# A change to a kernel

A Trainium2 kernel in raw Bass. Each change is traced through the code before it is run; then its result is given, and at the end why.

## The inputs

From the reference program:

~~~python
kernel_name = 'mk_vit_tower_postln_d1_tok_img256_r4_55465c'
~~~

The reference program's inputs, by name, type and shape:

~~~text
x: float32 [4, 1, 1024, 64]
L0_tok_d_gamma_batched: float32 [1024, 1024]
L0_tok_Wq: float32 [64, 64]
L0_tok_bq: float32 [64]
L0_tok_Wk: float32 [64, 64]
L0_tok_bk: float32 [64]
L0_tok_Wv: float32 [64, 64]
L0_tok_bv: float32 [64]
L0_tok_Wo: float32 [64, 64]
L0_tok_bo: float32 [64]
L0_tok_prelu_a: float32 []
L0_attn_W_in: float32 [64, 256]
L0_attn_b_in: float32 [256]
L0_attn_W_conv: float32 [128, 128]
L0_attn_b_conv: float32 [128]
L0_attn_A_log: float32 [128, 16]
L0_attn_W_bc: float32 [128, 32]
L0_attn_b_bc: float32 [32]
L0_attn_W_dt: float32 [128, 128]
L0_attn_b_dt: float32 [128]
L0_attn_W_out: float32 [128, 64]
L0_attn_b_out: float32 [64]
L0_ffn_route_id: int32 [64]
L0_ffn_Wi: float32 [128, 64]
L0_ffn_bi: float32 [128]
L0_ffn_Wr: float32 [2, 16, 128, 128]
L0_ffn_br: float32 [2, 16, 128]
L0_ffn_Ws: float32 [2, 1, 128, 128]
L0_ffn_bs: float32 [2, 1, 128]
L0_ffn_Wo: float32 [64, 128]
L0_ffn_bo: float32 [64]
~~~

## The kernel

This version passes the check below. Parts that the changes do not touch are left out, as marked.

~~~python
from collections import namedtuple
from contextlib import ExitStack
import concourse.bass as bass
from concourse import mybir
F32 = mybir.dt.float32
BF16 = mybir.dt.bfloat16
I32 = mybir.dt.int32
ALU = mybir.AluOpType
ACT = mybir.ActivationFunctionType
AX = mybir.AxisListType
P = 128
IMAGES = 4
T = 1024
D = 64
INNER = 128
STATES = 16
HID = 128
EXPERTS = 16
LAYERS = 2
HALF = T // 2
TILES = T // P
GROUPS = 64
GROUPS_IMG = GROUPS // IMAGES
GROUP = T // GROUPS_IMG
STEPS = STATES
EPS = 1e-5
SPLIT = (IMAGES - 1,)
Job = namedtuple("Job", "image state first halves at")
JOBS = []
for _b in range(IMAGES):
    for _first in (0, HALF) if _b in SPLIT else (0,):
        for _s in range(STATES):
            _halves = 1 if _b in SPLIT else 2
            JOBS.append(Job(_b, _s, _first, _halves, JOBS[-1].at + JOBS[-1].halves if JOBS else 0))
# ... lines 35 to 41 stand in the diff
SIDE_BC, SIDE_Q, SIDE_K0, SIDE_V, SIDE_K1 = range(5)
SIDE_USES = 5
SIDE_AT = {11: SIDE_Q, 12: SIDE_K0, 13: SIDE_V, 14: SIDE_K1}
USE_YT, USE_OUT1, USE_VAR1, USE_F0, USE_L1, USE_L2, USE_OUT2, USE_VAR2, USE_ROWS = 0, 2, 3, 4, 6, 8, 10, 11, 12
TAIL_USES = 13
TAIL_SETUP = 3
EARLY, LATE = 0, 1
RESIDUAL, REST, WHOLE = range(3)
# ... lines 50 to 56 left out
ACT_TAIL = {4: USE_OUT1, 5: USE_VAR1, 6: USE_F0, 7: USE_F0 + 1, 14: USE_OUT2, 15: USE_VAR2, 17: USE_ROWS}
DVE_TAIL = {2: USE_YT, 3: USE_YT + 1, 6: USE_VAR1, 8: USE_L1, 11: USE_L1 + 1, 12: USE_L2, 13: USE_L2 + 1, 16: USE_VAR2}
TAIL_FROM = {
    USE_OUT1: (USE_YT, USE_YT + 1), USE_L1: (USE_F0,), USE_L1 + 1: (USE_F0 + 1,), USE_L2: (USE_L1,),
    USE_L2 + 1: (USE_L1 + 1,), USE_OUT2: (USE_L2, USE_L2 + 1),
}
# ... lines 63 to 71 stand in the diff
BIAS_ROWS = 96
BIAS_STEPS = 6
PACK = [
    ("w_q", D), ("w_k", P), ("wvb", P), ("wo_tok", D), ("w_main_t", 2 * D), ("w_conv", INNER), ("b_main", 1),
    ("b_conv", 1), ("bo_tok", 1), ("prelu_a", 1), ("eps", 1), ("a_log", STATES),
    ("ident", P), ("w_gate", INNER), ("b_gate", 1), ("w_bc", 2 * STATES), ("b_bc", 1),
    ("w_dt", INNER), ("b_dt", 1), ("w_out_t", INNER), ("b_out", 1), ("w_i", HID), ("b_i", 1),
# ... lines 79 to 86 left out
def vit_layer(nc, xT, gammaT, packed, routed_w, route, out):
    with ExitStack() as ctx:
# ... lines 89 to 97 left out
        group_w = sb("group_w", [P, GROUPS_IMG, LAYERS, HID])
# ... lines 99 to 106 left out
        onehot = sb("onehot", [BIAS_ROWS, GROUPS], BF16)
        bias_w = sb("bias_w", [BIAS_ROWS, LAYERS * HID], BF16)
        route_ok = sb("route_ok", [1, 2, GROUPS])
        route_x = sb("route_x", [1, GROUPS], I32)
        w_out_c = sb("w_out_c", [P, D])
        w_o_c = sb("w_o_c", [P, D])
# ... lines 113 to 131 left out
        y_t = sb("y_t", [P, T])
        ln_x = sb("ln_x", [P, HALF])
        ln_q = sb("ln_q", [P, HALF])
        h1T = sb("h1T", [P, HALF])
        ln_y = sb("ln_y", [P, HALF])
        res = sb("res", [P, HALF])
        f = sb("f", [P, T])
        yg = f
# ... lines 140 to 145 left out
        acc_y = ps("acc_y", [P, T])
        slot = ps("decay", [P, T])
        work = ps("work", [P, T])
        acc_r = ps("acc_r", [P, HALF])
        tail = ps("tail", [P, HALF])
        bc_dram = nc.dram_tensor("bc_dram", (IMAGES, 2 * STATES, T), F32, kind="Internal").ap()
        def const(name, rows=P, row0=0):
            at, cols = PACK_AT[name]
            return pack[row0:row0 + rows, at:at + cols]
        ident = const("ident")
# ... lines 156 to 167 left out
        s_rt = sem("route_steps")
# ... lines 169 to 171 left out
        s_gw = [sem(f"group_weights_loaded_{g}") for g in range(2)]
        work_full = sem("work_full")
        work_read = sem("work_read")
        tail_full = sem("tail_full")
        tail_read = sem("tail_read")
# ... lines 177 to 180 left out
        half_y_read = [sem(f"y_of_half_{g}_read") for g in range(2)]
# ... lines 182 to 185 left out
        half_out = [sem(f"normed_of_half_{g}_ready") for g in range(2)]
# ... lines 187 to 196 left out
        s_bias = sem("biases_split")
# ... lines 198 to 209 left out
        scan_done = sem("half_scans_done")
        c_loaded = [sem(f"c_row_loaded_{i}") for i in range(3)]
        hc_ready = sem("halves_of_hc_ready")
        hc_used = sem("halves_of_hc_used")
        y_read = sem("y_read")
        ln_sq = sem("ln_squared")
        ln_log = sem("ln_log_steps")
        ln_out = sem("ln_out")
        rows_ready = sem("rows_ready")
        stored = sem("out_stored")
        PHASES = range(-1, IMAGES + 2)
        def parts(p, n):
            k = STEPS * p + n
            if 0 <= p < IMAGES and p in SPLIT:
                return [(2 * k, 2 * k + 1), (2 * k + 1, 2 * k + 2)]
            return [(2 * k, 2 * k + 2)]
        def last_steps(p, n, i):
# ... lines 227 to 235 stand in the diff
            head = p + 1 if p + 1 < IMAGES else None
            following = p + 2 if p + 2 < IMAGES else None
            return head, following, STEPS * p + n
        def scanned(k):
            return 0 <= k < STEPS * IMAGES
# ... lines 241 to 276 left out
        def gate_at(b):
            if b == 0:
                return slot, slot_full, slot_read, 8
            return work, work_full, work_read, work_use(b, 18)
        def dt_use(b):
            return work_use(b, 10 if b == 0 else 20)
# ... lines 283 to 293 stand in the diff
            _, full, _, before = tail_at(b, use)
            return full, before + 1
        def tail_taken(b, use):
            _, _, read, before = tail_at(b, use)
            return read, before + 1
        block = ctx.enter_context(nc.Block())
        @block.sync
        def _(sp):
            sp.dma_start(x_in[0:D, :], xT[0]).then_inc(s_x, 16)
            sp.dma_start(gam[:, 0, :], gammaT[0:P, :]).then_inc(s_gam[0], 16)
            for j in range(1, TILES):
                sp.dma_start(gam[:, j, :], gammaT[j * P:(j + 1) * P, :]).then_inc(s_gam[j], 16)
            sp.dma_start(expert_w[:, :, 0:EXPERTS, :], routed_w).then_inc(s_rw, 16)
            sp.wait_ge(first_full, 4)
            sp.dma_start(x_in[0:D, :], xT[1]).then_inc(s_x, 16)
            def rows(k, row0):
# ... lines 310 to 312 left out
                first, s = HALF * (n // TILES), 2 * (n % TILES)
# ... lines 314 to 317 left out
            def load_c(k):
                if k >= 3:
                    sp.wait_ge(hc_ready, 2 * (k - 2))
                sp.dma_start(into(c_row, k), rows(k, STATES)).then_inc(c_loaded[k % 3], 16)
            def load_b(k):
                b, n = k // STEPS, k % STEPS
                if n == 0:
                    sp.wait_ge(bc_stored, 64 * (b + 1))
                if k >= 3:
                    for q in begun(2 * (k - 3), 2 * (k - 2)):
                        sp.wait_ge(*ub_made(q))
                sp.dma_start(into(b_row, k), rows(k, 0)).then_inc(b_loaded[k % 3], 16)
# ... lines 330 to 333 left out
            def load_group(b, g):
                if b >= 1:
                    sp.wait_ge(*tail_filled(b - 1, USE_L2 + g // 8))
                sp.dma_start(group_w[:, g, :, :].unsqueeze(2), expert_w[:, :, bass.ds(chosen[g], 1), :])\
                    .then_inc(s_gw[g // 8], 16)
            def load_late_group(g):
# ... lines 340 to 345 stand in the diff
                    if head is not None and n == 11:
                        sp.wait_ge(side_read, side_use(head, SIDE_BC) + 1)
                        for i in range(4):
                            sp.dma_start(bc_dram[head, :, i * 256:(i + 1) * 256], bc[32 * i:32 * i + 32, :])\
# ... lines 350 to 354 left out
                    if n == STEPS - 1 and p + 3 < IMAGES:
                        if head == 0:
                            sp.wait_ge(next_full, 4)
                        else:
                            sp.wait_ge(side_full, side_use(head, SIDE_K1) + 1)
                        sp.dma_start(x_in[0:D, :], xT[p + 3]).then_inc(s_x, 16)
# ... lines 361 to 363 left out
                    if 0 <= p < ALONE and 4 <= n < 12:
                        if p == 0 and n == 4:
                            sp.wait_ge(s_rt, 6)
                            sp.wait_ge(s_cw, 3)
                        for g in (2 * n - 8, 2 * n - 7):
                            look_up_group(p, g)
# ... lines 370 to 383 stand in the diff
                    first = g * HALF + i * HALF // 2
                    sp.dma_start(out[ALONE, first:first + HALF // 2, :].rearrange("(c t) d -> t c d", t=P),
                                 half_res[g].rearrange("p (c i d) -> p i c d", d=D, i=2)[:, i, :, :]).then_inc(stored, 16)
            sp.wait_ge(stored, 32 * ALONE + 64)
        @block.tensor
        def _(pe):
# ... lines 390 to 393 left out
            nc.tensor.matmul(tail[:, 0:D], const("wvb", D), const("wo_tok", D), start=True, stop=True)\
                .then_inc(tail_full, 1)
            def folded_weights():
                pe.wait_ge(tail_read, 1)
                nc.tensor.matmul(tail[:, 192:192 + INNER], const("w_main_t"), const("w_conv"), start=True, stop=True)
                nc.tensor.matmul(tail[:, 320:321], const("w_conv"), const("b_main"), start=True, stop=True)\
                    .then_inc(tail_full, 1)
            def keep_warm(bank, times):
                for _ in range(times):
                    nc.tensor.matmul(bank[:, 0:2 * INNER], gam[:, 0, 0:P], gam[:, 0, 0:2 * INNER], start=True, stop=True)
            def keys(i, bank):
                return nc.tensor.matmul(bank, const("w_k"), x_in[:, i * HALF:(i + 1) * HALF], start=True, stop=True)
            def queries(bank):
                for i in range(2):
                    mm = nc.tensor.matmul(bank[D * i:D * i + D, :], const("w_q"), x_in[:, i * HALF:(i + 1) * HALF],
                                          start=True, stop=True)
                return mm
            def values(bank):
                for c in range(TILES):
                    mm = nc.tensor.matmul(bank[:, c * D:(c + 1) * D], x_in[:, c * P:(c + 1) * P], wvo[:, :],
# ... lines 414 to 434 left out
            def side_projection(b, use):
                pe.wait_ge(side_read, side_use(b, use))
                if use == SIDE_Q:
                    pe.wait_ge(s_x, 16 * (b + 2))
                    mm = queries(acc_r)
                elif use == SIDE_V:
                    mm = values(acc_r)
                else:
                    mm = keys(use == SIDE_K1, acc_r[:, :])
# ... lines 444 to 458 left out
            def retention(b, j):
# ... lines 460 to 465 left out
                for i in range(2):
                    mm = nc.tensor.matmul(acc_r[D * i:D * i + D, :], v_sb[:, j, :],
# ... lines 468 to 486 left out
            def from_xc(b):
                pe.wait_ge(work_read, conv_use(b) + 2)
                for i in range(4):
                    mm = nc.tensor.matmul(acc_r[32 * i:32 * i + 32, 0:256], const("w_bc"),
# ... lines 491 to 497 left out
            def states_out(q):
# ... lines 499 to 503 left out
                if job.state == 0 and job.image:
                    pe.wait_ge(y_read, job.image)
                for c in range(job.halves * TILES // 2):
                    at, to = job.at % 6 * HALF + c * P, job.first + c * P
                    mm = nc.tensor.matmul(acc_y[:, to:to + P], hc[:, at:at + P], ident,
                                          start=(job.state == 0 and c % 4 == 0), stop=(job.state == STATES - 1),
                                          is_transpose=True, skip_group_check=True)
                mm.then_inc(hc_used, job.halves)
            def begin_tail(b, use):
                _, _, read, before = tail_at(b, use)
                pe.wait_ge(read, before)
            def residual(b, use):
                begin_tail(b, use)
                source = hT[:, b % 2, :] if use == USE_OUT1 else h1T[:, :]
                nc.tensor.matmul(tail_at(b, use)[0], const("centre"), source, start=True, stop=False,
# ... lines 519 to 576 stand in the diff
                                     skip_group_check=True)
            def half_layer(g, layer, i, bank, columns):
                if layer == 0:
                    pe.wait_ge(s_lw[g], 16 * 8)
                pe.wait_ge(half_f_ready[g][i], F_IN if layer == 0 else F_L1)
                first = GROUPS_IMG * ALONE + 8 * g + 4 * i
# ... lines 583 to 586 left out
                for e in range(4):
                    at = columns.start + e * GROUP
                    mm = nc.tensor.matmul(bank[:, at:at + GROUP], late_w[:, 8 * g + 4 * i + e, layer, :],
                                          half_f[g][:, (4 * i + e) * GROUP:(4 * i + e + 1) * GROUP],
                                          start=False, stop=True, skip_group_check=True)
                mm.then_inc(half_full[g], 1)
            def half_tail(g, part):
                bank_a, bank_b, bank_c = half_banks(g)
# ... lines 595 to 604 stand in the diff
                            at = g * HALF + i * HALF // 2 + c * P
                            mm = nc.tensor.transpose(bank[:, c * P:(c + 1) * P], y_t[:, at:at + P], ident)
                        mm.then_inc(full, 1)
                if part == "out1":
                    for i in range(2):
                        pe.wait_ge(half_f_ready[g][i], F_YG)
                        mm = nc.tensor.matmul(bank_c[D * i:D * i + D, chunk(0)], w_out_c[:, :], half_f[g][:, chunk(i)],
                                              start=False, stop=True, skip_group_check=True)
                    mm.then_inc(full, 1)
                if part == "var1":
                    pe.wait_ge(half_sq[g], 1)
                    nc.tensor.matmul(bank_a[:, chunk(0)], const("average"), half_q[g], start=True, stop=True)\
                        .then_inc(full, 1)
                if part == "f":
                    pe.wait_ge(half_out[g], 1)
                    for i, bank in enumerate((bank_a, bank_b)):
                        nc.tensor.matmul(bank[:, chunk(0)], const("w_i", D, D * i), half_h1[g][D * i:D * i + D, :],
                                         start=True, stop=True).then_inc(full, 1)
                if part == "layer1":
                    half_layer(g, 0, 0, bank_a, chunk(0))
                    half_layer(g, 0, 1, bank_b, chunk(0))
                    nc.tensor.matmul(bank_c[:, chunk(0)], const("centre"), half_h1[g], start=True, stop=False,
                                     skip_group_check=True)
# ... lines 628 to 630 left out
                if part == "out2":
                    for i in range(2):
                        pe.wait_ge(half_f_ready[g][i], F_L2)
                        mm = nc.tensor.matmul(bank_c[D * i:D * i + D, chunk(0)], w_o_c[:, :], half_f[g][:, chunk(i)],
# ... lines 635 to 638 left out
                    nc.tensor.matmul(bank_b[:, chunk(0)], const("average"), half_q[g], start=True, stop=True)\
                        .then_inc(full, 1)
                if part == "rows":
                    pe.wait_ge(half_out[g], 2)
                    for c in range(TILES // 4):
                        mm = nc.tensor.transpose(bank_a[:, c * P:(c + 1) * P], half_y[g][:, c * P:(c + 1) * P], ident)
                    mm.then_inc(full, 1)
            def centred_weights():
# ... lines 647 to 652 left out
                mm = nc.tensor.matmul(tail[:, 257:258], const("centre"), const("b_o"), start=True, stop=True)
                mm.then_inc(tail_full, 1)
# ... lines 655 to 658 left out
            for p in range(-1, IMAGES):
                for n in range(STEPS):
                    head, following, k = step_of(p, n)
                    for b, m in last_steps(p, n, 0):
                        last_part(b, m, EARLY)
                    if head is not None and n + 1 < TILES:
                        scores(head, n + 1)
# ... lines 666 to 681 stand in the diff
                                half_tail(0, HALF_PE[2 * n + i])
                    if head is not None and n == 9:
                        conv_product(head)
                    if head is not None and n == 10:
# ... lines 686 to 692 left out
                    if p != ALONE:
                        for b, m in last_steps(p, n, 0):
                            last_part(b, m, LATE)
                    if head is not None and n == 9:
                        gate_product(head)
                    if p == -1 and n == 8:
# ... lines 699 to 727 stand in the diff
        def _(act):
            act.dma_start(pack[:, 0:PACK_FIRST], packed[:, 0:PACK_FIRST]).then_inc(s_pack, 16)
            act.dma_start(pack[:, PACK_FIRST:], packed[:, PACK_FIRST:]).then_inc(s_pack2, 16)
            act.preload_act_table_set("natural_log_exp_and_others")
            act.dma_start(route_i[:, :], route.partition_broadcast(BIAS_ROWS)).then_inc(s_route, 16)
            act.wait_ge(s_pack, 16)
            nc.scalar.activation(neg_a[:, :], const("a_log"), ACT.Exp).then_inc(s_ea, 1)
            at = PACK_AT["bo_tok"][0]
            nc.scalar.activation(neg_ba[:, :], pack[:, at:at + 2], ACT.Copy, scale=-1.0).then_inc(s_neg, 1)
            def decay_exp(q, target, columns):
                job = JOBS[q]
                if job.state == 0 and job.first == 0:
                    act.wait_ge(delta_ready, 2 * job.image + 2)
# ... lines 741 to 750 left out
            def fill_slot(q):
# ... lines 752 to 757 left out
                for at, halves in ((job.at, 1), (job.at + 1, 1)) if in_halves else ((job.at, job.halves),):
                    if at + halves > 2:
                        act.wait_ge(scan_done, at + halves - 2)
                    first = job.first + (at - job.at) * HALF
# ... lines 762 to 809 left out
            def gates(b):
                pair, full, read, before = gate_at(b)
                if b >= 2:
                    act.wait_ge(*tail_taken(b - 2, USE_YT + 1))
                for i in range(2):
                    at = slice(i * HALF, (i + 1) * HALF)
                    act.wait_ge(full, before + i + 1)
                    nc.scalar.activation(gate[:, b % 2, at], pair[:, at], ACT.Silu, bias=const("b_gate")).then_inc(read, 1)
            def softplus_parts(b):
                if b >= 2:
                    act.wait_ge(decay_ready, 2 * STEPS * (b - 1))
                    act.wait_ge(u_ready, b - 1)
                for i in range(2):
                    act.wait_ge(work_full, dt_use(b) + i + 1)
                    at = slice(i * HALF, (i + 1) * HALF)
                    nc.scalar.activation(delta[:, b % 2, at], work[:, at], ACT.Abs, bias=const("b_dt")).then_inc(sp_step, 1)
                    nc.scalar.activation(work[:, at], work[:, at], ACT.Relu, bias=const("b_dt")).then_inc(sp_step, 1)
            def softplus_curve(b):
                act.wait_ge(sp_step, 6 * b + 4)
# ... lines 829 to 842 stand in the diff
                    if count:
                        act.wait_ge(ln_out, count)
                    bias = b_c[:, 0:1] if use == USE_OUT1 else b_c[:, 1:2]
                    nc.scalar.activation(ln_q[:, :], bank[:, :], ACT.Square, bias=bias).then_inc(ln_sq, 1)
                    nc.scalar.activation(ln_x[:, :], bank[:, :], ACT.Identity, bias=bias)\
                        .then_inc(tail_taken(b, use)[0], 1)
                if use in (USE_VAR1, USE_VAR2):
                    count = 2 * b + (use == USE_VAR2)
                    act.wait_ge(*tail_filled(b, use))
                    nc.scalar.activation(bank[:, :], bank[:, :], ACT.Ln, bias=const("eps")).then_inc(ln_log, 1)
                    act.wait_ge(ln_log, 2 * count + 1)
                    nc.scalar.activation(bank[:, :], bank[:, :], ACT.Exp, scale=-0.5).then_inc(ln_log, 1)
                if use == USE_ROWS:
                    act.wait_ge(*tail_filled(b, use))
                    if b:
                        act.wait_ge(stored, 32 * b)
                    nc.scalar.activation(res[:, :], bank[:, :], ACT.Copy).then_inc(rows_ready, 1)
                    act.wait_ge(rows_ready, b + 1)
                    act.sem_inc(tail_taken(b, use)[0], 1)
                if use in RELUS:
                    i = (use - USE_L1) % 2
                    act.wait_ge(*tail_filled(b, use))
                    nc.scalar.activation(f[:, i * HALF:(i + 1) * HALF], bank[:, :], ACT.Relu)\
                        .then_inc(tail_taken(b, use)[0], 1)
                if use in (USE_F0, USE_F0 + 1):
                    i = use - USE_F0
                    act.wait_ge(*tail_filled(b, use))
                    nc.scalar.activation(f[:, i * HALF:(i + 1) * HALF], bank[:, :], ACT.Relu, bias=const("b_i"))\
                        .then_inc(tail_taken(b, use)[0], 1)
            def half_tail(g, part):
                bank_a, bank_b, bank_c = half_banks(g)
                full = half_full[g]
                if part == "y":
                    act.wait_ge(hc_used, 2 * STEPS * ALONE + STATES * (g + 1))
                    if g == 0:
                        act.wait_ge(*tail_filled(ALONE - 1, USE_YT + 1))
                    for i in range(2):
                        columns = slice(g * HALF + i * HALF // 2, g * HALF + (i + 1) * HALF // 2)
                        nc.scalar.activation(y_t[:, columns], acc_y[:, columns], ACT.Copy).then_inc(half_y_read[g], 1)
                if part in ("square1", "square2"):
                    second = part == "square2"
                    act.wait_ge(full, FULL_OUT2 if second else FULL_OUT1)
                    nc.scalar.activation(half_q[g], bank_c[:, chunk(0)], ACT.Square, bias=b_c[:, second:second + 1])\
                        .then_inc(half_sq[g], 1)
                    if second:
                        act.wait_ge(half_out[g], 1)
                    nc.scalar.activation(half_x[g], bank_c[:, chunk(0)], ACT.Identity, bias=b_c[:, second:second + 1])\
                        .then_inc(half_x_ready[g], 1)
                if part in ("log1", "log2"):
                    second = part == "log2"
                    bank = bank_b if second else bank_a
                    act.wait_ge(full, FULL_VAR2 if second else FULL_VAR1)
                    nc.scalar.activation(bank[:, chunk(0)], bank[:, chunk(0)], ACT.Ln, bias=const("eps"))\
                        .then_inc(half_log[g], 1)
                    act.wait_ge(half_log[g], 3 if second else 1)
                    nc.scalar.activation(bank[:, chunk(0)], bank[:, chunk(0)], ACT.Exp, scale=-0.5)\
                        .then_inc(half_log[g], 1)
                if part == "f":
                    for i, bank in enumerate((bank_a, bank_b)):
                        if g == 0 or i == 0:
                            act.wait_ge(full, FULL_F + i)
                            nc.scalar.activation(half_f[g][:, chunk(i)], bank[:, chunk(0)], ACT.Relu, bias=const("b_i"))\
                                .then_inc(half_f_ready[g][i], 1)
                if part in ("layer1", "layer2"):
                    second = part == "layer2"
                    for i, bank in enumerate((bank_a, bank_b)):
                        if g == 0 or i == 1:
                            act.wait_ge(full, (FULL_L2 if second else FULL_L1) + i)
                            nc.scalar.activation(half_f[g][:, chunk(i)], bank[:, chunk(second)], ACT.Relu)\
                                .then_inc(half_f_ready[g][i], 1)
                if part == "rows":
                    act.wait_ge(full, FULL_ROWS)
                    nc.scalar.activation(half_res[g], bank_a[:, chunk(0)], ACT.Copy).then_inc(half_rows[g], 1)
            first_evictions()
            for p in PHASES:
                for n in range(STEPS):
# ... lines 919 to 921 left out
                    for i, (start, end) in enumerate(parts(p, n)):
# ... lines 923 to 938 left out
                        if i == 0 and following is not None and head > 0 and n in SIDE_AT:
                            side_eviction(head, SIDE_AT[n])
                        for q in ended(start, end):
                            if JOBS[q].halves == 1 and JOBS[q].first == 0:
# ... lines 943 to 958 stand in the diff
                half_tail(1, "layer2")
                half_tail(1, "square2")
                half_tail(1, "log2")
                half_tail(1, "rows")
# ... lines 963 to 1008 left out
        def _(dve):
# ... lines 1010 to 1116 left out
            def weight_scores(b, j):
# ... lines 1118 to 1124 left out
                if TILES * b + j >= 2:
                    dve.wait_ge(gv_done, TILES * b + j - 1)
# ... lines 1127 to 1134 left out
            def step_sizes(b):
                dve.wait_ge(sp_step, 6 * b + 6)
                for i in range(2):
                    at = slice(i * HALF, (i + 1) * HALF)
                    nc.vector.tensor_tensor(delta[:, b % 2, at], work[:, at], delta[:, b % 2, at], ALU.add)\
                        .then_inc(delta_ready, 1)
                dve.wait_ge(delta_ready, 2 * b + 2)
                dve.sem_inc(work_read, 2)
            def inputs(b):
# ... lines 1144 to 1151 stand in the diff
                    _, _, read, before = gate_at(b)
# ... lines 1153 to 1159 stand in the diff
                        .then_inc(tail_taken(b, use)[0], 1)
                if use in (USE_VAR1, USE_VAR2):
                    count = 2 * b + (use == USE_VAR2)
                    dve.wait_ge(ln_log, 2 * count + 2)
                    if use == USE_VAR1 and b:
                        dve.wait_ge(*tail_filled(b - 1, USE_OUT2))
                    if use == USE_VAR2 and b:
                        dve.wait_ge(*tail_filled(b - 1, USE_ROWS))
                    nc.vector.tensor_tensor(h1T[:, :] if use == USE_VAR1 else ln_y[:, :], ln_x[:, :], bank[:, :],
                                            ALU.mult).then_inc(ln_out, 1)
                    dve.wait_ge(ln_out, count + 1)
                    dve.sem_inc(tail_taken(b, use)[0], 1)
            def half_tail(g, part):
                bank_a, bank_b, bank_c = half_banks(g)
                full = half_full[g]
                if part == "y":
                    for i, bank in enumerate((bank_a, bank_b)):
                        dve.wait_ge(full, FULL_Y + i)
                        at = g * HALF + i * HALF // 2
                        nc.vector.tensor_tensor(half_f[g][:, chunk(i)], gate[:, ALONE % 2, at:at + HALF // 2],
                                                bank[:, chunk(0)], ALU.mult).then_inc(half_f_ready[g][i], 1)
                if part in ("var1", "var2"):
                    second = part == "var2"
                    bank = bank_b if second else bank_a
                    dve.wait_ge(half_log[g], 4 if second else 2)
                    dve.wait_ge(half_x_ready[g], 1 + second)
                    nc.vector.tensor_tensor((half_y if second else half_h1)[g], half_x[g], bank[:, chunk(0)], ALU.mult)\
                        .then_inc(half_out[g], 1)
                if part == "f":
                    dve.wait_ge(full, FULL_F + 1)
                    nc.vector.tensor_scalar(half_f[g][:, chunk(1)], bank_b[:, chunk(0)], const("b_i"), 0.0, ALU.add, ALU.max)\
                        .then_inc(half_f_ready[g][1], 1)
                if part in ("layer1", "layer2"):
                    second = part == "layer2"
                    dve.wait_ge(full, FULL_L2 if second else FULL_L1)
                    nc.vector.tensor_scalar(half_f[g][:, chunk(0)], bank_a[:, chunk(second)], 0.0, None, ALU.max)\
                        .then_inc(half_f_ready[g][0], 1)
            for p in PHASES:
                for n in range(STEPS):
# ... lines 1199 to 1205 left out
                    for i, (start, end) in enumerate(parts(p, n)):
                        for q in ended(start, end):
                            if q:
                                scan_job(q)
# ... lines 1210 to 1215 stand in the diff
                        prelu(head)
                    if head == 0 and n == 11:
                        next_evictions((0, 1, 2))
                    if head is not None and n == 12:
                        step_sizes(head)
                    if head is not None and n == 13:
# ... lines 1222 to 1224 left out
                    if p != ALONE:
                        for b, m in last_steps(p, n, 0):
                            last_part(b, m)
                    if p == -1 and n == 8:
                        routes()
                        centred_weights()
                        split_biases()
# ... lines 1232 to 1237 stand in the diff
                half_tail(1, "layer2")
                half_tail(1, "var2")
            end_of_program()
# ... lines 1241 to 1286 left out
    for layer in range(LAYERS):
# ... lines 1288 to 1309 left out
~~~

## The check

Each version is built for the chip and then run in the instruction-level simulator with its race detector on. The run must end, and the outputs must be finite and agree with the reference within bounds. A version can fail by a data race, a semaphore race, a deadlock, NaN or inf, wrong values, a read of memory that it has not written, or a refusal by the build. The simulator fills memory that was never written with NaN and refuses most reads of bytes that still belong to an earlier tile.

## Change 1, to the kernel above

~~~diff
--- before.py
+++ after.py
@@ -35,7 +35,7 @@
 TOTAL = 2 * STATES * IMAGES
 JOB_OF = {job.at + i: q for q, job in enumerate(JOBS) for i in range(job.halves)}
 VECTOR_JOBS = [q for q, job in enumerate(JOBS)
-               if job.state in ((0, 4, 8, 10, 14) if job.image not in SPLIT else range(0, STATES, 2))]
+               if job.state in ((0, 4, 8, 10, 14) if job.image not in SPLIT else (0, 2, 4, 5, 7, 9, 11, 13, 15))]
 GPSIMD_JOBS = [q for q in range(len(JOBS)) if q not in VECTOR_JOBS]
 LAST_JOB = len(JOBS) - 1
 FIRST_WORK_USES, WORK_USES = 12, 22
@@ -63,9 +63,23 @@
 ALONE = IMAGES - 1
 LAST_STEPS = 19
 RELUS = (USE_L1, USE_L1 + 1, USE_L2, USE_L2 + 1)
-HALF_PE = {20: "y", 21: "out1", 22: "var1", 24: "f", 25: "layer1", 27: "layer2", 28: "out2", 29: "var2", 31: "rows"}
-HALF_ACT = {20: "y", 22: "square1", 23: "log1", 24: "f", 26: "layer1", 28: "layer2", 29: "square2", 30: "log2", 31: "rows"}
-HALF_DVE = {21: "y", 23: "var1", 30: "var2"}
+BESIDE = ALONE - 1
+BESIDE_TAIL = (USE_YT, USE_OUT1, USE_F0, USE_L1, USE_L2, USE_OUT2, USE_VAR2, USE_ROWS)
+BESIDE_WORK = (USE_YT + 1, USE_VAR1, USE_F0 + 1, USE_L1 + 1, USE_L2 + 1)
+BESIDE_PE = {
+    5: (USE_YT, USE_YT + 1), 7: (USE_OUT1,), 9: (USE_VAR1,), 12: (USE_F0, USE_F0 + 1), 14: (USE_L1,), 15: (USE_L1 + 1,),
+    16: (USE_L2,), 17: (USE_L2 + 1,), 19: (USE_OUT2,), 21: (USE_VAR2,), 24: (USE_ROWS,),
+}
+BESIDE_Y = 3
+BESIDE_ACT = {
+    7: (USE_OUT1,), 9: (USE_VAR1,), 12: (USE_F0, USE_F0 + 1), 14: (USE_L1,), 15: (USE_L1 + 1,), 16: (USE_L2,),
+    17: (USE_L2 + 1,), 19: (USE_OUT2,), 21: (USE_VAR2,), 24: (USE_ROWS,),
+}
+BESIDE_DVE = {5: (USE_YT,), 6: (USE_YT + 1,), 11: (USE_VAR1,), 23: (USE_VAR2,)}
+BESIDE_STORE = 13
+HALF_PE = {21: "y", 22: "out1", 24: "var1", 27: "f", 29: "layer1", 31: "layer2"}
+HALF_ACT = {19: "y", 22: "square1", 24: "log1", 27: "f", 29: "layer1", 31: "layer2"}
+HALF_DVE = {21: "y", 26: "var1"}
 FULL_Y, FULL_OUT1, FULL_VAR1, FULL_F, FULL_L1, FULL_L2, FULL_OUT2, FULL_VAR2, FULL_ROWS = 1, 3, 4, 5, 7, 9, 11, 12, 13
 F_YG, F_IN, F_L1, F_L2 = 1, 2, 3, 4
 WARM_FROM, WARM_TO = 2, 20
@@ -227,9 +241,7 @@
             steps = []
             if i == 0 and 0 <= p - 2 < ALONE - 1 and n + STEPS < LAST_STEPS:
                 steps.append((p - 2, n + STEPS))
-            if p == ALONE:
-                steps += [(p - 1, m) for m in range(LAST_STEPS) if 2 + 8 * m // 5 == 2 * n + i]
-            elif i == 0 and 0 <= p - 1 < ALONE:
+            if i == 0 and 0 <= p - 1 < BESIDE:
                 steps.append((p - 1, n))
             return steps
         def step_of(p, n):
@@ -283,11 +295,16 @@
         def side_use(b, use):
             return use if b == 0 else 1 + SIDE_USES * (b - 1) + use
         def tail_at(b, use):
+            if b == BESIDE and use in BESIDE_WORK:
+                return (work[:, 0:HALF], work_full, work_read,
+                        FIRST_WORK_USES + WORK_USES * ALONE + BESIDE_WORK.index(use))
+            if b == BESIDE:
+                return tail[:, :], tail_full, tail_read, TAIL_SETUP + TAIL_USES * b + BESIDE_TAIL.index(use)
             return tail[:, :], tail_full, tail_read, TAIL_SETUP + TAIL_USES * b + use
         def half_banks(g):
             if g == 0:
                 return work[:, 0:HALF], work[:, HALF:T], acc_r[:, :]
-            return slot[:, HALF:T], tail[:, :], work[:, HALF:T]
+            return slot[:, HALF:T], tail[:, :], slot[:, 0:HALF]
         def chunk(i):
             return slice(i * HALF // 2, (i + 1) * HALF // 2)
         def tail_filled(b, use):
@@ -340,6 +357,11 @@
                 sp.wait_ge(work_read, work_use(ALONE, 2 * TILES))
                 sp.dma_start(late_w[:, g, :, :].unsqueeze(2), expert_w[:, :, bass.ds(chosen[g], 1), :])\
                     .then_inc(s_lw[g // 8], 16)
+            def store_rows(b):
+                sp.wait_ge(rows_ready, b + 1)
+                for g in range(2):
+                    sp.dma_start(out[b, g * HALF:(g + 1) * HALF, :].rearrange("(c t) d -> t c d", t=P),
+                                 res[:, :].rearrange("p (c i d) -> p i c d", d=D, i=2)[:, g, :, :]).then_inc(stored, 16)
             for p in PHASES:
                 for n in range(STEPS):
                     head, following, k = step_of(p, n)
@@ -370,14 +392,11 @@
                     if 0 <= p < ALONE and n >= 12:
                         for g in range(4 * n - 48, 4 * n - 44):
                             load_group(p, g)
-                    for i in range(len(parts(p, n))):
-                        for b, m in last_steps(p, n, i):
-                            if m == LAST_STEPS - 1:
-                                sp.wait_ge(rows_ready, b + 1)
-                                for g in range(2):
-                                    sp.dma_start(out[b, g * HALF:(g + 1) * HALF, :].rearrange("(c t) d -> t c d", t=P),
-                                                 res[:, :].rearrange("p (c i d) -> p i c d", d=D, i=2)[:, g, :, :])\
-                                        .then_inc(stored, 16)
+                    for b, m in last_steps(p, n, 0):
+                        if m == LAST_STEPS - 1:
+                            store_rows(b)
+                    if p == ALONE and n == BESIDE_STORE:
+                        store_rows(BESIDE)
             for g in range(2):
                 sp.wait_ge(half_rows[g], 1)
                 for i in range(2):
@@ -519,58 +538,65 @@
                                  skip_group_check=True)
             def last_part(b, n, half_step):
                 for use, part in TAIL_FILL.get((n, half_step), ()):
-                    bank = tail_at(b, use)[0]
                     if part == RESIDUAL:
                         residual(b, use)
-                        continue
-                    if part == WHOLE:
-                        begin_tail(b, use)
-                    if use in (USE_YT, USE_YT + 1):
-                        i = use - USE_YT
-                        pe.wait_ge(y_read, b + 1)
-                        for c in range(4 * i, 4 * i + 4):
-                            mm = nc.tensor.transpose(bank[:, (c % 4) * P:(c % 4 + 1) * P], y_t[:, c * P:(c + 1) * P],
-                                                     ident)
-                    elif use in (USE_OUT1, USE_OUT2):
-                        weights, source = (w_out_c, yg) if use == USE_OUT1 else (w_o_c, f)
-                        for i in range(2):
-                            mm = nc.tensor.matmul(bank[D * i:D * i + D, :], weights[:, :],
-                                                  source[:, i * HALF:(i + 1) * HALF],
-                                                  start=False, stop=True, skip_group_check=True)
-                    elif use in (USE_VAR1, USE_VAR2):
-                        pe.wait_ge(ln_sq, 2 * b + (1 if use == USE_VAR1 else 2))
-                        mm = nc.tensor.matmul(bank[:, :], const("average"), ln_q[:, :], start=True, stop=True)
-                    elif use in (USE_F0, USE_F0 + 1):
-                        i = use - USE_F0
-                        pe.wait_ge(ln_out, 2 * b + 1)
-                        mm = nc.tensor.matmul(bank[:, :], const("w_i", D, D * i), h1T[D * i:D * i + D, :],
-                                              start=True, stop=True)
-                    elif use in (USE_L1, USE_L1 + 1, USE_L2, USE_L2 + 1):
-                        layer, i = (use - USE_L1) // 2, (use - USE_L1) % 2
-                        if b == 0 and use == USE_L1:
-                            pe.wait_ge(s_bias, BIAS_STEPS)
-                            pe.wait_ge(s_rt, 3)
-                        if layer == 0:
-                            pe.wait_ge(s_gw[i], 16 * 8 * (b + 1))
-                        first = GROUPS_IMG * b + 8 * i
-                        nc.tensor.matmul(bank[:, :].rearrange("p (g t) -> p g t", t=GROUP),
-                                         bias_w[:, layer * HID:(layer + 1) * HID],
-                                         onehot[:, first:first + 8].unsqueeze(2).broadcast_to([BIAS_ROWS, 8, GROUP]),
-                                         start=True, stop=False, skip_group_check=True)
-                        for g in range(8 * i, 8 * i + 8):
-                            mm = nc.tensor.matmul(bank[:, (g % 8) * GROUP:(g % 8 + 1) * GROUP], group_w[:, g, layer, :],
-                                                  f[:, g * GROUP:(g + 1) * GROUP], start=False, stop=True,
-                                                  skip_group_check=True)
-                    elif use == USE_ROWS:
-                        pe.wait_ge(ln_out, 2 * b + 2)
-                        for c in range(TILES // 2):
-                            mm = nc.tensor.transpose(bank[:, c * P:(c + 1) * P], ln_y[:, c * P:(c + 1) * P], ident)
-                    mm.then_inc(tail_filled(b, use)[0], 1)
+                    else:
+                        fill_tail(b, use, part)
+            def fill_tail(b, use, part):
+                bank = tail_at(b, use)[0]
+                if part == WHOLE and use in (USE_OUT1, USE_OUT2):
+                    residual(b, use)
+                elif part == WHOLE:
+                    begin_tail(b, use)
+                if b == BESIDE:
+                    for source in TAIL_FROM.get(use, ()):
+                        pe.wait_ge(*tail_taken(b, source))
+                if use in (USE_YT, USE_YT + 1):
+                    i = use - USE_YT
+                    pe.wait_ge(y_read, b + 1)
+                    for c in range(4 * i, 4 * i + 4):
+                        mm = nc.tensor.transpose(bank[:, (c % 4) * P:(c % 4 + 1) * P], y_t[:, c * P:(c + 1) * P],
+                                                 ident)
+                elif use in (USE_OUT1, USE_OUT2):
+                    weights, source = (w_out_c, yg) if use == USE_OUT1 else (w_o_c, f)
+                    for i in range(2):
+                        mm = nc.tensor.matmul(bank[D * i:D * i + D, :], weights[:, :],
+                                              source[:, i * HALF:(i + 1) * HALF],
+                                              start=False, stop=True, skip_group_check=True)
+                elif use in (USE_VAR1, USE_VAR2):
+                    pe.wait_ge(ln_sq, 2 * b + (1 if use == USE_VAR1 else 2))
+                    mm = nc.tensor.matmul(bank[:, :], const("average"), ln_q[:, :], start=True, stop=True)
+                elif use in (USE_F0, USE_F0 + 1):
+                    i = use - USE_F0
+                    pe.wait_ge(ln_out, 2 * b + 1)
+                    mm = nc.tensor.matmul(bank[:, :], const("w_i", D, D * i), h1T[D * i:D * i + D, :],
+                                          start=True, stop=True)
+                elif use in (USE_L1, USE_L1 + 1, USE_L2, USE_L2 + 1):
+                    layer, i = (use - USE_L1) // 2, (use - USE_L1) % 2
+                    if b == 0 and use == USE_L1:
+                        pe.wait_ge(s_bias, BIAS_STEPS)
+                        pe.wait_ge(s_rt, 3)
+                    if layer == 0:
+                        pe.wait_ge(s_gw[i], 16 * 8 * (b + 1))
+                    first = GROUPS_IMG * b + 8 * i
+                    nc.tensor.matmul(bank[:, :].rearrange("p (g t) -> p g t", t=GROUP),
+                                     bias_w[:, layer * HID:(layer + 1) * HID],
+                                     onehot[:, first:first + 8].unsqueeze(2).broadcast_to([BIAS_ROWS, 8, GROUP]),
+                                     start=True, stop=False, skip_group_check=True)
+                    for g in range(8 * i, 8 * i + 8):
+                        mm = nc.tensor.matmul(bank[:, (g % 8) * GROUP:(g % 8 + 1) * GROUP], group_w[:, g, layer, :],
+                                              f[:, g * GROUP:(g + 1) * GROUP], start=False, stop=True,
+                                              skip_group_check=True)
+                elif use == USE_ROWS:
+                    pe.wait_ge(ln_out, 2 * b + 2)
+                    for c in range(TILES // 2):
+                        mm = nc.tensor.transpose(bank[:, c * P:(c + 1) * P], ln_y[:, c * P:(c + 1) * P], ident)
+                mm.then_inc(tail_filled(b, use)[0], 1)
             def half_residual(g, bank):
                 if g == 0:
                     pe.wait_ge(side_read, side_use(ALONE, SIDE_BC) + 1)
                 else:
-                    pe.wait_ge(half_out[0], 2)
+                    pe.wait_ge(scan_done, TOTAL - 1)
                 for i in range(2):
                     nc.tensor.matmul(bank[D * i:D * i + D, chunk(0)], const("centre", D, D * g)[:, D * g:D * g + D],
                                      hT[D * g:D * g + D, ALONE % 2, chunk(i)], start=True, stop=False,
@@ -595,10 +621,10 @@
                 full = half_full[g]
                 if part == "y":
                     if g == 0:
-                        pe.wait_ge(work_read, FIRST_WORK_USES + WORK_USES * ALONE)
+                        pe.wait_ge(*tail_taken(BESIDE, BESIDE_WORK[-1]))
                     else:
                         pe.wait_ge(scan_done, TOTAL)
-                        pe.wait_ge(tail_read, TAIL_SETUP + TAIL_USES * ALONE)
+                        pe.wait_ge(*tail_taken(BESIDE, BESIDE_TAIL[-1]))
                     for i, bank in enumerate((bank_a, bank_b)):
                         pe.wait_ge(half_y_read[g], 1 + i)
                         for c in range(TILES // 4):
@@ -666,16 +692,17 @@
                     if head is not None and n < TILES:
                         retention(head, n)
                     for i, (start, end) in enumerate(parts(p, n)):
-                        if i:
-                            for b, m in last_steps(p, n, i):
-                                last_part(b, m, EARLY)
                         if p == ALONE and WARM_FROM <= 2 * n + i < WARM_TO:
                             keep_warm(work[:, HALF:T], 1)
+                        if p == ALONE and 2 * n + i >= 22:
+                            if 2 * n + i == 22:
+                                pe.wait_ge(half_y_read[0], 2)
+                            keep_warm(acc_y, 1)
                         for q in ended(start - 4, end - 4):
                             states_out(q)
                         if p == ALONE:
-                            for b, m in last_steps(p, n, i):
-                                last_part(b, m, LATE)
+                            for use in BESIDE_PE.get(2 * n + i, ()):
+                                fill_tail(BESIDE, use, WHOLE)
                             if 2 * n + i in HALF_PE:
                                 if HALF_PE[2 * n + i] == "y":
                                     half_residual(0, half_banks(0)[2])
@@ -699,29 +726,29 @@
                         centred_weights()
                         keep_warm(slot, 2)
             def end_of_program():
-                half_residual(1, half_banks(1)[2])
                 for q in ended(TOTAL - 4, TOTAL - 2):
                     states_out(q)
-                pe.wait_ge(scan_done, TOTAL)
-                keep_warm(slot, 1)
+                half_residual(1, half_banks(1)[2])
+                keep_warm(acc_y, 1)
                 for q in ended(TOTAL - 2, TOTAL):
                     states_out(q)
-                keep_warm(slot, 1)
+                half_tail(0, "out2")
                 half_tail(1, "y")
-                keep_warm(slot, 1)
+                half_tail(0, "var2")
                 half_tail(1, "out1")
-                keep_warm(slot, 1)
+                keep_warm(acc_y, 1)
+                half_tail(0, "rows")
                 half_tail(1, "var1")
-                keep_warm(slot, 3)
+                keep_warm(acc_y, 3)
                 half_tail(1, "f")
-                keep_warm(slot, 1)
+                keep_warm(acc_y, 1)
                 half_tail(1, "layer1")
                 half_tail(1, "layer2")
-                keep_warm(slot, 1)
+                keep_warm(acc_y, 1)
                 half_tail(1, "out2")
-                keep_warm(slot, 1)
+                keep_warm(acc_y, 1)
                 half_tail(1, "var2")
-                keep_warm(slot, 3)
+                keep_warm(acc_y, 3)
                 half_tail(1, "rows")
             end_of_program()
         @block.scalar
@@ -829,14 +856,16 @@
                 nc.scalar.activation(delta[:, b % 2, :], delta[:, b % 2, :], ACT.Exp, scale=-1.0).then_inc(sp_step, 1)
                 act.wait_ge(sp_step, 6 * b + 5)
                 nc.scalar.activation(delta[:, b % 2, :], delta[:, b % 2, :], ACT.Ln, bias=1.0).then_inc(sp_step, 1)
+            def y_out(b):
+                act.wait_ge(hc_used, 2 * STEPS * (b + 1))
+                nc.scalar.activation(y_t[:, :], acc_y[:, :], ACT.Copy).then_inc(y_read, 1)
             def last_part(b, n):
                 if n == 1:
-                    act.wait_ge(hc_used, 2 * STEPS * (b + 1))
-                    nc.scalar.activation(y_t[:, :], acc_y[:, :], ACT.Copy).then_inc(y_read, 1)
-                use = ACT_TAIL.get(n)
-                if b == ALONE - 1 and DVE_TAIL.get(n) in RELUS:
-                    use = DVE_TAIL[n]
-                bank = None if use is None else tail_at(b, use)[0]
+                    y_out(b)
+                if n in ACT_TAIL:
+                    take_tail(b, ACT_TAIL[n])
+            def take_tail(b, use):
+                bank = tail_at(b, use)[0]
                 if use in (USE_OUT1, USE_OUT2):
                     count = 2 * b + (use == USE_OUT2)
                     act.wait_ge(*tail_filled(b, use))
@@ -943,16 +972,24 @@
                                 save_carry(q)
                         for b, m in last_steps(p, n, i):
                             last_part(b, m)
-                        if p == ALONE and 2 * n + i in HALF_ACT:
-                            half_tail(0, HALF_ACT[2 * n + i])
                         for q in range(len(JOBS)):
                             if own_limit(start) <= JOBS[q].at < own_limit(end) and on_vector(q):
                                 own_decay(q)
+                        if p == ALONE:
+                            if 2 * n + i == BESIDE_Y:
+                                y_out(BESIDE)
+                            for use in BESIDE_ACT.get(2 * n + i, ()):
+                                take_tail(BESIDE, use)
+                            if 2 * n + i in HALF_ACT:
+                                half_tail(0, HALF_ACT[2 * n + i])
                     if head is not None and n == 8:
                         act.preload_act_table_set("silu_and_others")
             def end_of_program():
                 half_tail(1, "y")
+                half_tail(0, "square2")
+                half_tail(0, "log2")
                 half_tail(1, "square1")
+                half_tail(0, "rows")
                 half_tail(1, "log1")
                 half_tail(1, "f")
                 half_tail(1, "layer1")
@@ -1144,8 +1181,10 @@
                 dve.wait_ge(delta_ready, 2 * b + 2)
                 nc.vector.tensor_tensor(u[:, b % 2, :], delta[:, b % 2, :], xc, ALU.mult).then_inc(u_ready, 1)
             def last_part(b, n):
-                use = DVE_TAIL.get(n)
-                bank = None if use is None else tail_at(b, use)[0]
+                if n in DVE_TAIL:
+                    take_tail(b, DVE_TAIL[n])
+            def take_tail(b, use):
+                bank = tail_at(b, use)[0]
                 if use in (USE_YT, USE_YT + 1):
                     at = slice((use - USE_YT) * HALF, (use - USE_YT + 1) * HALF)
                     dve.wait_ge(*tail_filled(b, use))
@@ -1153,7 +1192,7 @@
                     dve.wait_ge(read, before + 2)
                     nc.vector.tensor_tensor(yg[:, at], gate[:, b % 2, at], bank[:, :], ALU.mult)\
                         .then_inc(tail_taken(b, use)[0], 1)
-                if use in RELUS and b < ALONE - 1:
+                if use in RELUS:
                     i = (use - USE_L1) % 2
                     dve.wait_ge(*tail_filled(b, use))
                     nc.vector.tensor_scalar(f[:, i * HALF:(i + 1) * HALF], bank[:, :], 0.0, None, ALU.max)\
@@ -1210,6 +1249,8 @@
                         if p == ALONE:
                             for b, m in last_steps(p, n, i):
                                 last_part(b, m)
+                            for use in BESIDE_DVE.get(2 * n + i, ()):
+                                take_tail(BESIDE, use)
                             if 2 * n + i in HALF_DVE:
                                 half_tail(0, HALF_DVE[2 * n + i])
                     if head is not None and n == 8:
@@ -1232,6 +1273,7 @@
             def end_of_program():
                 weigh_last()
                 half_tail(1, "y")
+                half_tail(0, "var2")
                 half_tail(1, "var1")
                 half_tail(1, "f")
                 half_tail(1, "layer1")
~~~

### Trace

1. The diff, hunk by hunk.
- `VECTOR_JOBS`: image 3 states become (0, 2, 4, 5, 7, 9, 11, 13, 15).
- Tables: `BESIDE = 2` gets its own half-step schedule; `HALF_*` move; half 0's out2, var2 and rows leave the loop.
- `last_steps`: only images 0 and 1 remain in it.
- `tail_at`: five uses of image 2 move to `work[:, 0:HALF]` with `work_full`/`work_read`.
- `half_banks(1)`: third bank is now `slot[:, 0:HALF]`.
- SP: `store_rows`, image 2 at n=13.
- PE: `fill_tail`; `half_residual(1)` waits on `scan_done`; half "y" waits change; warm matmuls go to `acc_y`; LATE parts in the last phase are replaced; the end is interleaved.
- ACT and DVE: `y_out`, `take_tail`, reordered ends.

2. Which steps does `last_steps` still give at p=3? `0 <= p - 2 < 2` with n+16 < 19 gives (1,16), (1,17), (1,18) at n=0, 1, 2. `p - 1 < BESIDE` is 2 < 2, false. DVE runs VAR2 at 16, ACT ROWS at 17, SP the store at 18. PE calls only EARLY for these at p=3, because the LATE call inside the half loop is gone and the other is under `if p != ALONE`. A LATE entry at 16 or above in `TAIL_FILL` would be lost. That table is left out. ROWS is read by ACT at 17 and its input comes from DVE at 16, so an EARLY fill at 17 fits; the printed lines show no loss.

3. Do the counters of image 2 match? Tail base is 3+26 = 29. `BESIDE_TAIL` gives YT 29, OUT1 30, F0 31, L1 32, L2 33, OUT2 34, VAR2 35, ROWS 36. Work base is 12+66 = 78: YT+1 78, VAR1 79, F0+1 80, L1+1 81, L2+1 82. The old half "y" waited for `work_read` 78, so that value is reachable. PE fills in the order YT, YT+1, OUT1, VAR1, F0, F0+1, L1, L1+1, L2, L2+1, OUT2, VAR2, ROWS, which is each list's order. Takers: DVE YT, YT+1, VAR1, VAR2; ACT the other nine. Each increments `tail_taken(b, use)[0]` once, so `tail_read` ends at 37 and `work_read` at 83. Half 1 waits for 37, half 0 for 83. The counts agree.

4. Does splitting the counter drop an ordering the single one gave? OUT1 reads both halves of `yg`; `residual` waits tail 30, and the `BESIDE` loop adds `tail_taken` of YT (30) and YT+1 (79). VAR1 waits `ln_sq` 5. F0 and F0+1 wait `ln_out` 5. L1 and L1+1 wait on F0 and F0+1, L2 on L1, and OUT2 on L2 and L2+1 (83). ACT overwrites `f` in place only after `tail_filled`, and the Trainium skill (TensorE: Matmul & The Clock Gate) has matmuls complete in program order, so earlier reads of `f` are finished. Closed by `pe.wait_ge(*tail_taken(b, source))`.

5. Can the new half-step positions wait in a circle? At h=3, PE `ended(96+3-4, 96+4-4)` reaches 96, so `hc_used` 96 and ACT `y_out(2)` at h=3 is met; at h=4 PE's `y_read` 3 is met. YT: PE 5, DVE 5. YT+1: DVE 6. OUT1: PE 7, ACT 7. VAR1: PE 9, ACT 9, DVE 11. F0: PE 12, ACT 12. Middle: L1 14 to L2+1 17 on PE and ACT alike. Last: OUT2 19, VAR2 PE 21, ACT 21, DVE 23, ROWS PE 24, ACT 24. ROWS waits `stored` 64, made by the image 1 store at n=2. SP waits `rows_ready` 3 at n=13, after h=24. No printed wait points backward.

6. Layer norm counters: image 2 has VAR1 count 4, ACT waits `ln_log` 9, DVE 10; VAR2 count 5, 11 and 12. Images 0 and 1 supplied 8. OUT1 waits `ln_out` 4, OUT2 waits 5. All match.

7. Do the `work` banks collide? Image 2 uses the lower bank; `keep_warm(work[:, HALF:T], 1)` runs h=2 to 19 in the upper. Half 0's "y" at h=21 waits `work_read` 83. No overlap.

8. Does `keep_warm(acc_y, 1)` destroy live sums? It writes columns 0 to 255, bank 0 of `acc_y`. From h=22 PE first waits `half_y_read[0]` 2, made by ACT at h=19 after `hc_used` 112 (PE h=19: 96+20-4 = 112). Second-half states accumulate in columns 512 and up, another bank, and the skill's PSUM page limits `first_mm` to the 2 KiB bank of the output. ACT's later read of half 1 is in that other bank too.

9. Is `slot[:, 0:HALF]` free for the residual? TOTAL is 128. `fill_slot` waits `scan_done` at+halves-2, a two-half rotation, so index 126 has the lower half and 127 the upper. `scan_done` 127 frees the lower, and no further fill follows. PE no longer warms `slot` after that, so the residual survives until out1(1). The slot column line itself is left out; `half_tail(1,"y")` using the upper half after TOTAL agrees.

10. End order. PE: out2(0), y(1), var2(0), out1(1), rows(0), var1(1). ACT: y(1), square2(0), log2(0), square1(1), rows(0), log1(1). DVE: y(1), var2(0), var1(1). out2(0) needs F_L2 from ACT h=31. y(1) needs ACT y(1), first in its list. var2(0) needs square2(0). out1(1) needs DVE y(1). rows(0) needs DVE var2(0), which needs log2(0). var1(1) needs square1(1). Acyclic. `half_full[0]` reaches 11, 12, 13, matching the constants.

11. Could the half buffers share bytes with `ln_x` or `f`? Their definitions are left out. The earlier schedule had image 2's VAR2 at 2+25 = 27 while half 0's square1 wrote `half_x[0]` at 22, and OUT2 at 24 after half "y" wrote `half_f[0]` at 21; the new overlap for half 0 is no wider.

12. The `VECTOR_JOBS` edit makes jobs 4 and 5 adjacent, and 15 next to the following 0; the last job becomes a vector one. `GPSIMD_JOBS` is the complement, so each job has one owner. The consumers are mostly left out; nothing printed breaks.

13. Stores: `stored` totals 96+64 = 160, equal to `32 * ALONE + 64`.

14. No fault is met in the printed lines. The riskiest new access is the residual in `slot[:, 0:HALF]`, closed by `pe.wait_ge(scan_done, TOTAL - 1)`. Remaining doubt lies in the dropped LATE call and the adjacent vector jobs. The forecast is a pass.

Verdict before the run: it passes the check (chance of passing: 73 in 100).

### Result

The version passed the check. It also gave the right result on a Trainium2 chip.

## Why change 1 passed

A near version failed with a data race:

~~~text
RaceCondition: Single-core race (core 0)
WRITE(f) without proper synchronization with prior op READ(f) which is PE instruction #763, but this WRITE is only synchronized with PE instructions through #750.
Prior Instruction I-2433 :  PE Matmult out=[dt.float32@tail_set+32768:[[512, 64], [1, 512]]] in=[dt.float32@f_set+512:[[1024, 128], [1, 512]], dt.float32@w_out_c_set:[[64, 128], [1, 64]]] start_tensor_calc=False stop_tensor_calc=True tile_size=(128, 64) tile_position=(0, 64)  update:S[tail_full]++1
[cut]
~~~

From that version to this one:

~~~diff
--- before.py
+++ after.py
@@ -549,4 +549,7 @@
                 elif part == WHOLE:
                     begin_tail(b, use)
+                if b == BESIDE:
+                    for source in TAIL_FROM.get(use, ()):
+                        pe.wait_ge(*tail_taken(b, source))
                 if use in (USE_YT, USE_YT + 1):
                     i = use - USE_YT
~~~

The change could most easily have broken where image 2's tail divides its uses between two banks with separate counters. Before, `USE_YT` and `USE_YT + 1` both counted on `tail_read`, so `USE_OUT1`'s wait before filling covered both. Now `USE_YT + 1` counts on `work_read`, and the residual's `begin_tail` waits only for `tail_read` 30, which is `USE_YT`. The product still reads both halves of `yg`, which is `f`. What restores the order is `pe.wait_ge(*tail_taken(b, source))` over `TAIL_FROM`; for `USE_YT + 1` that is `work_read` 79.

The near version lacks just that loop. Its message names the PE read: a matmul on `f_set+512` with `w_out_c_set`, updating `tail_full`, hence the second half of an out1 product. The writer is not named. Likely it is DVE's `USE_YT + 1` product into `yg`, ordered only behind its own transposes (PE through #750), with the read (#763) executed first. A later ReLU into that half would have waited for PE work after #763.

The rule comes from the code: a wait on one semaphore does not by itself cover a later write that is counted only on another. The near run bears it out for this pair. The version itself passed the simulator and gave the right result on a chip.

The trace in hindsight. Step 4 decided it: it asks what the split counter drops and closes it with the line the near version lacks, with 30 and 79 recounted correctly. Step 14 names the `slot[:, 0:HALF]` residual as riskiest; the near run shows the out1 read to be a real break point, while no run without the `scan_done` wait is shown. Steps 2 (`TAIL_FILL`), 9 (the slot's columns), 11 (shared bytes) and 12 (users of the job lists) rested on left-out lines. The pass settles for the simulator that no fill was lost and that the new job lists work, and the chip gave the right result too.

To carry over. When a change moves some uses of a serially counted bank to another bank with its own semaphore, list every consumer that relied on the single count to cover several producers, and check that it now waits on each producer's counter.
